# Layer-0 chunks 4 to 6 moved from fp32 matmuls to split float32r matmuls, with the high and low parts made on the Pool engine

A Trainium2 kernel in raw Bass, reviewed for correctness before it was run.

## The reference

~~~python
import numpy as np
import jax
import jax.numpy as jnp
def _softmax(x, axis=-1):
    return jax.nn.softmax(x, axis=axis)
def _gelu(x):
    return jax.nn.gelu(x, approximate=True)
def _silu(x):
    return jax.nn.silu(x)
def _sigmoid(x):
    return jax.nn.sigmoid(x)
def _layernorm(x, axis=-1, eps=1e-05):
    m = jnp.mean(x, axis=axis, keepdims=True)
    v = jnp.var(x, axis=axis, keepdims=True)
    return (x - m) / jnp.sqrt(v + eps)
def _scatter_add(tgt, idx, src, axis=0):
    return tgt.at[idx].add(src)
def _segment_sum(src, seg, n):
    return jax.ops.segment_sum(src, seg, n)
kernel_name = 'mk_dlrm_tower_d1_rec_r8_afcc7a'
def setup_inputs(seed: int=0):
    np.random.seed(seed)
    _w = jnp.asarray
    def _rec_inputs():
        import jax
        import jax.numpy as jnp
        _tk = jax.random.key(seed)
        dense_ctx = jax.random.normal(jax.random.fold_in(_tk, 190), (512, 16), jnp.float32)
        ids = jnp.stack([jax.random.randint(jax.random.fold_in(_tk, 200 + f), (512,), 0, v, jnp.int32) for f, v in enumerate([125000, 125000, 1250, 1250, 12500, 1000, 1250, 125000, 1000, 1000, 1000, 1250, 1250, 1250, 1250, 1250, 12500, 1000, 12500, 1000, 1250, 125000, 125000, 125000, 1250, 125000, 125000, 1000, 125000, 12500, 12500, 1000, 1250, 12500, 12500, 125000, 1250, 125000, 1250])], axis=1)
        tbl_0 = 0.05 * jax.random.normal(jax.random.fold_in(_tk, 500 + 0), (125000, 16), jnp.float32)
        tbl_1 = 0.05 * jax.random.normal(jax.random.fold_in(_tk, 500 + 1), (125000, 16), jnp.float32)
        tbl_2 = 0.05 * jax.random.normal(jax.random.fold_in(_tk, 500 + 2), (1250, 16), jnp.float32)
        tbl_3 = 0.05 * jax.random.normal(jax.random.fold_in(_tk, 500 + 3), (1250, 16), jnp.float32)
        tbl_4 = 0.05 * jax.random.normal(jax.random.fold_in(_tk, 500 + 4), (12500, 16), jnp.float32)
        tbl_5 = 0.05 * jax.random.normal(jax.random.fold_in(_tk, 500 + 5), (1000, 16), jnp.float32)
        tbl_6 = 0.05 * jax.random.normal(jax.random.fold_in(_tk, 500 + 6), (1250, 16), jnp.float32)
        tbl_7 = 0.05 * jax.random.normal(jax.random.fold_in(_tk, 500 + 7), (125000, 16), jnp.float32)
        tbl_8 = 0.05 * jax.random.normal(jax.random.fold_in(_tk, 500 + 8), (1000, 16), jnp.float32)
        tbl_9 = 0.05 * jax.random.normal(jax.random.fold_in(_tk, 500 + 9), (1000, 16), jnp.float32)
        tbl_10 = 0.05 * jax.random.normal(jax.random.fold_in(_tk, 500 + 10), (1000, 16), jnp.float32)
        tbl_11 = 0.05 * jax.random.normal(jax.random.fold_in(_tk, 500 + 11), (1250, 16), jnp.float32)
        tbl_12 = 0.05 * jax.random.normal(jax.random.fold_in(_tk, 500 + 12), (1250, 16), jnp.float32)
        tbl_13 = 0.05 * jax.random.normal(jax.random.fold_in(_tk, 500 + 13), (1250, 16), jnp.float32)
        tbl_14 = 0.05 * jax.random.normal(jax.random.fold_in(_tk, 500 + 14), (1250, 16), jnp.float32)
        tbl_15 = 0.05 * jax.random.normal(jax.random.fold_in(_tk, 500 + 15), (1250, 16), jnp.float32)
        tbl_16 = 0.05 * jax.random.normal(jax.random.fold_in(_tk, 500 + 16), (12500, 16), jnp.float32)
        tbl_17 = 0.05 * jax.random.normal(jax.random.fold_in(_tk, 500 + 17), (1000, 16), jnp.float32)
        tbl_18 = 0.05 * jax.random.normal(jax.random.fold_in(_tk, 500 + 18), (12500, 16), jnp.float32)
        tbl_19 = 0.05 * jax.random.normal(jax.random.fold_in(_tk, 500 + 19), (1000, 16), jnp.float32)
        tbl_20 = 0.05 * jax.random.normal(jax.random.fold_in(_tk, 500 + 20), (1250, 16), jnp.float32)
        tbl_21 = 0.05 * jax.random.normal(jax.random.fold_in(_tk, 500 + 21), (125000, 16), jnp.float32)
        tbl_22 = 0.05 * jax.random.normal(jax.random.fold_in(_tk, 500 + 22), (125000, 16), jnp.float32)
        tbl_23 = 0.05 * jax.random.normal(jax.random.fold_in(_tk, 500 + 23), (125000, 16), jnp.float32)
        tbl_24 = 0.05 * jax.random.normal(jax.random.fold_in(_tk, 500 + 24), (1250, 16), jnp.float32)
        tbl_25 = 0.05 * jax.random.normal(jax.random.fold_in(_tk, 500 + 25), (125000, 16), jnp.float32)
        tbl_26 = 0.05 * jax.random.normal(jax.random.fold_in(_tk, 500 + 26), (125000, 16), jnp.float32)
        tbl_27 = 0.05 * jax.random.normal(jax.random.fold_in(_tk, 500 + 27), (1000, 16), jnp.float32)
        tbl_28 = 0.05 * jax.random.normal(jax.random.fold_in(_tk, 500 + 28), (125000, 16), jnp.float32)
        tbl_29 = 0.05 * jax.random.normal(jax.random.fold_in(_tk, 500 + 29), (12500, 16), jnp.float32)
        tbl_30 = 0.05 * jax.random.normal(jax.random.fold_in(_tk, 500 + 30), (12500, 16), jnp.float32)
        tbl_31 = 0.05 * jax.random.normal(jax.random.fold_in(_tk, 500 + 31), (1000, 16), jnp.float32)
        tbl_32 = 0.05 * jax.random.normal(jax.random.fold_in(_tk, 500 + 32), (1250, 16), jnp.float32)
        tbl_33 = 0.05 * jax.random.normal(jax.random.fold_in(_tk, 500 + 33), (12500, 16), jnp.float32)
        tbl_34 = 0.05 * jax.random.normal(jax.random.fold_in(_tk, 500 + 34), (12500, 16), jnp.float32)
        tbl_35 = 0.05 * jax.random.normal(jax.random.fold_in(_tk, 500 + 35), (125000, 16), jnp.float32)
        tbl_36 = 0.05 * jax.random.normal(jax.random.fold_in(_tk, 500 + 36), (1250, 16), jnp.float32)
        tbl_37 = 0.05 * jax.random.normal(jax.random.fold_in(_tk, 500 + 37), (125000, 16), jnp.float32)
        tbl_38 = 0.05 * jax.random.normal(jax.random.fold_in(_tk, 500 + 38), (1250, 16), jnp.float32)
        _rk = jax.random.fold_in(_tk, 7)
        W_top1 = 0.05 * jax.random.normal(jax.random.fold_in(_tk, 801), (400, 512), jnp.float32)
        W_top2 = 0.0441942 * jax.random.normal(jax.random.fold_in(_tk, 802), (512, 256), jnp.float32)
        W_top3 = 0.0625 * jax.random.normal(jax.random.fold_in(_tk, 803), (256, 1), jnp.float32)
        b_top1 = jnp.zeros((512,), jnp.float32)
        b_top2 = jnp.zeros((256,), jnp.float32)
        return (dense_ctx, ids, tbl_0, tbl_1, tbl_2, tbl_3, tbl_4, tbl_5, tbl_6, tbl_7, tbl_8, tbl_9, tbl_10, tbl_11, tbl_12, tbl_13, tbl_14, tbl_15, tbl_16, tbl_17, tbl_18, tbl_19, tbl_20, tbl_21, tbl_22, tbl_23, tbl_24, tbl_25, tbl_26, tbl_27, tbl_28, tbl_29, tbl_30, tbl_31, tbl_32, tbl_33, tbl_34, tbl_35, tbl_36, tbl_37, tbl_38, W_top1, b_top1, W_top2, b_top2, W_top3)
    dense_ctx, ids, tbl_0, tbl_1, tbl_2, tbl_3, tbl_4, tbl_5, tbl_6, tbl_7, tbl_8, tbl_9, tbl_10, tbl_11, tbl_12, tbl_13, tbl_14, tbl_15, tbl_16, tbl_17, tbl_18, tbl_19, tbl_20, tbl_21, tbl_22, tbl_23, tbl_24, tbl_25, tbl_26, tbl_27, tbl_28, tbl_29, tbl_30, tbl_31, tbl_32, tbl_33, tbl_34, tbl_35, tbl_36, tbl_37, tbl_38, W_top1, b_top1, W_top2, b_top2, W_top3 = _rec_inputs()
    def _L0_rec_setup():
        import jax, jax.numpy as jnp
        import numpy as np
        B, F0, D = (512, 39, 16)
        CIN = [128, 128, 128]
        def _cin_layer(X0, Xi, W, b):
            H = W.shape[0]
            F0_, Fi = (X0.shape[1], Xi.shape[1])
            Wr = W.reshape(H, F0_, Fi)
            return jnp.einsum('hjk,bjd,bkd->bhd', Wr, X0, Xi) + b[None, :, None]
        key = jax.random.key(seed)
        ks = jax.random.split(key, 4)
        x = jax.random.normal(ks[0], (B, F0, D), dtype=jnp.float32)
        fields = [F0] + CIN
        inp = {'embedded_features': x}
        for i in range(len(CIN)):
            cin = F0 * fields[i]
            cout = fields[i + 1]
            kw = jax.random.fold_in(ks[1], i)
            inp[f'W{i}'] = jax.random.normal(kw, (cout, cin), dtype=jnp.float32) / np.sqrt(cin)
            inp[f'b{i}'] = jnp.zeros((cout,), dtype=jnp.float32)
        return inp
    _L0_rec_all = _L0_rec_setup()
    _L0_rec_in = {k: v for k, v in _L0_rec_all.items() if k in ('W0', 'b0', 'W1', 'b1', 'W2', 'b2')}
    del _L0_rec_all
    return {'dense_ctx': dense_ctx, 'ids': ids, 'tbl_0': tbl_0, 'tbl_1': tbl_1, 'tbl_2': tbl_2, 'tbl_3': tbl_3, 'tbl_4': tbl_4, 'tbl_5': tbl_5, 'tbl_6': tbl_6, 'tbl_7': tbl_7, 'tbl_8': tbl_8, 'tbl_9': tbl_9, 'tbl_10': tbl_10, 'tbl_11': tbl_11, 'tbl_12': tbl_12, 'tbl_13': tbl_13, 'tbl_14': tbl_14, 'tbl_15': tbl_15, 'tbl_16': tbl_16, 'tbl_17': tbl_17, 'tbl_18': tbl_18, 'tbl_19': tbl_19, 'tbl_20': tbl_20, 'tbl_21': tbl_21, 'tbl_22': tbl_22, 'tbl_23': tbl_23, 'tbl_24': tbl_24, 'tbl_25': tbl_25, 'tbl_26': tbl_26, 'tbl_27': tbl_27, 'tbl_28': tbl_28, 'tbl_29': tbl_29, 'tbl_30': tbl_30, 'tbl_31': tbl_31, 'tbl_32': tbl_32, 'tbl_33': tbl_33, 'tbl_34': tbl_34, 'tbl_35': tbl_35, 'tbl_36': tbl_36, 'tbl_37': tbl_37, 'tbl_38': tbl_38, 'W_top1': W_top1, 'b_top1': b_top1, 'W_top2': W_top2, 'b_top2': b_top2, 'W_top3': W_top3, 'L0_rec_W0': _L0_rec_in['W0'], 'L0_rec_b0': _L0_rec_in['b0'], 'L0_rec_W1': _L0_rec_in['W1'], 'L0_rec_b1': _L0_rec_in['b1'], 'L0_rec_W2': _L0_rec_in['W2'], 'L0_rec_b2': _L0_rec_in['b2']}
def reference(dense_ctx, ids, tbl_0, tbl_1, tbl_2, tbl_3, tbl_4, tbl_5, tbl_6, tbl_7, tbl_8, tbl_9, tbl_10, tbl_11, tbl_12, tbl_13, tbl_14, tbl_15, tbl_16, tbl_17, tbl_18, tbl_19, tbl_20, tbl_21, tbl_22, tbl_23, tbl_24, tbl_25, tbl_26, tbl_27, tbl_28, tbl_29, tbl_30, tbl_31, tbl_32, tbl_33, tbl_34, tbl_35, tbl_36, tbl_37, tbl_38, W_top1, b_top1, W_top2, b_top2, W_top3, L0_rec_W0, L0_rec_b0, L0_rec_W1, L0_rec_b1, L0_rec_W2, L0_rec_b2):
    import jax
    import jax.numpy as jnp
    def _L0_rec_ref(embedded_features, W0, b0, W1, b1, W2, b2):
        import jax, jax.numpy as jnp
        import numpy as np
        B, F0, D = (512, 39, 16)
        CIN = [128, 128, 128]
        def _cin_layer(X0, Xi, W, b):
            H = W.shape[0]
            F0_, Fi = (X0.shape[1], Xi.shape[1])
            Wr = W.reshape(H, F0_, Fi)
            return jnp.einsum('hjk,bjd,bkd->bhd', Wr, X0, Xi) + b[None, :, None]
        X0 = embedded_features
        Ws = [(W0, b0), (W1, b1), (W2, b2)]
        Xi = X0
        res = []
        for W, b in Ws:
            Xi = _cin_layer(X0, Xi, W, b)
            res.append(Xi.sum(axis=2))
        return jnp.concatenate(res, axis=1)
    e = jnp.stack([tbl_0[ids[:, 0]], tbl_1[ids[:, 1]], tbl_2[ids[:, 2]], tbl_3[ids[:, 3]], tbl_4[ids[:, 4]], tbl_5[ids[:, 5]], tbl_6[ids[:, 6]], tbl_7[ids[:, 7]], tbl_8[ids[:, 8]], tbl_9[ids[:, 9]], tbl_10[ids[:, 10]], tbl_11[ids[:, 11]], tbl_12[ids[:, 12]], tbl_13[ids[:, 13]], tbl_14[ids[:, 14]], tbl_15[ids[:, 15]], tbl_16[ids[:, 16]], tbl_17[ids[:, 17]], tbl_18[ids[:, 18]], tbl_19[ids[:, 19]], tbl_20[ids[:, 20]], tbl_21[ids[:, 21]], tbl_22[ids[:, 22]], tbl_23[ids[:, 23]], tbl_24[ids[:, 24]], tbl_25[ids[:, 25]], tbl_26[ids[:, 26]], tbl_27[ids[:, 27]], tbl_28[ids[:, 28]], tbl_29[ids[:, 29]], tbl_30[ids[:, 30]], tbl_31[ids[:, 31]], tbl_32[ids[:, 32]], tbl_33[ids[:, 33]], tbl_34[ids[:, 34]], tbl_35[ids[:, 35]], tbl_36[ids[:, 36]], tbl_37[ids[:, 37]], tbl_38[ids[:, 38]]], axis=1)
    z = _L0_rec_ref(e, L0_rec_W0, L0_rec_b0, L0_rec_W1, L0_rec_b1, L0_rec_W2, L0_rec_b2)
    z = z.reshape(z.shape[0], -1)
    h = jnp.concatenate([z, dense_ctx], axis=1)
    h = jnp.maximum(h @ W_top1 + b_top1, 0.0)
    h = jnp.maximum(h @ W_top2 + b_top2, 0.0)
    y = h @ W_top3
    return y
_drawn_inputs = setup_inputs
def setup_inputs(seed=0):
    import zlib
    import numpy as np
    out = dict(_drawn_inputs(seed))
    spreads = {'b_top1': (0.0, 0.1),
     'b_top2': (0.0, 0.1),
     'L0_rec_b0': (0.0, 0.1),
     'L0_rec_b1': (0.0, 0.1),
     'L0_rec_b2': (0.0, 0.1)}
    factors = {'tbl_0': 8.0,
     'tbl_1': 6.227,
     'tbl_2': 5.293,
     'tbl_3': 7.271,
     'tbl_4': 8.0,
     'tbl_5': 8.0,
     'tbl_6': 8.0,
     'tbl_7': 6.831,
     'tbl_8': 8.0,
     'tbl_9': 8.0,
     'tbl_10': 8.0,
     'tbl_11': 6.733,
     'tbl_12': 8.0,
     'tbl_13': 8.0,
     'tbl_14': 4.287,
     'tbl_15': 5.762,
     'tbl_16': 8.0,
     'tbl_17': 8.0,
     'tbl_18': 8.0,
     'tbl_19': 5.973,
     'tbl_20': 7.11,
     'tbl_21': 8.0,
     'tbl_22': 8.0,
     'tbl_23': 8.0,
     'tbl_24': 8.0,
     'tbl_25': 7.382,
     'tbl_26': 6.047,
     'tbl_27': 8.0,
     'tbl_28': 8.0,
     'tbl_29': 8.0,
     'tbl_30': 6.691,
     'tbl_31': 6.253,
     'tbl_32': 8.0,
     'tbl_33': 6.674,
     'tbl_34': 8.0,
     'tbl_35': 7.776,
     'tbl_36': 8.0,
     'tbl_37': 6.761,
     'tbl_38': 8.0,
     'L0_rec_W0': 3.219}
    for name, (base, spread) in spreads.items():
        noise = np.random.default_rng([zlib.crc32(name.encode()), seed]).standard_normal(out[name].shape)
        drawn = base * np.exp(spread * noise) if base else spread * noise
        out[name] = jnp.asarray(drawn.astype(out[name].dtype))
    for name, factor in factors.items():
        out[name] = (out[name] * factor).astype(out[name].dtype)
    return out
~~~

## The kernel before

This version passed the check below.

Parts that the change does not touch are left out, as marked.

~~~python
from contextlib import ExitStack
import concourse.bass as bass
from concourse import mybir
F32 = mybir.dt.float32
F32R = mybir.dt.float32r
I32 = mybir.dt.int32
ALU = mybir.AluOpType
ACT = mybir.ActivationFunctionType
AX = mybir.AxisListType
P = 128
BATCH, FIELDS, DIM, HID = 512, 39, 16, 128
CTX = 16
TOP1, TOP2 = 512, 256
TILE_B = P // DIM
TILES = 4
GROUP_B = TILE_B * TILES
GROUP_N = P * TILES
GROUPS = BATCH // GROUP_B
NT = GROUPS * TILES
QUARTERS = P // GROUP_B
PER_Q = -(-FIELDS // QUARTERS)
SHORT_Q = FIELDS - PER_Q * (QUARTERS - 1)
COLS = QUARTERS * PER_Q
REPS, CHUNKS = 3, 7
ROWS = REPS * FIELDS
LAST_ROWS = 2 * FIELDS
HALF = (FIELDS - 1) // 2
BANK_F = 4
BANKS = -(-FIELDS // BANK_F)
LAST_F = FIELDS - BANK_F * (BANKS - 1)
GRAM = FIELDS + 1
ACT_BANKS = (1, 2, 4, 5, 7, 8, 9)
DVE_BANKS = (0, 3, 6)
N_ACT, N_DVE = len(ACT_BANKS), len(DVE_BANKS)
ACT_RING, DVE_RING = 4, 2
RING = ACT_RING + DVE_RING
N_ACC = 2
BEGINS = DVE_BANKS[0:N_ACC]
PARTS = N_ACC * BANK_F + 1
DVE_ORDER = (("sum before", 8), ("scale", 0), ("sum before", 9), ("scale", 3), ("sum", 1), ("sum", 2),
             ("sum", 4), ("fold before", 0), ("scale", 6), ("sum", 5), ("sum", 7), ("sum", 6))
SUM_ORDER = (1, 2, 4, 5, 7, 6, 8, 9)
N_SUM = len(SUM_ORDER)
GRAM_AT = 3
GRAM_COPY_AT = 4
GATHERS_OF_TILE = (2, 4, 4, 0)
LAYER0_SLOTS = ((0, 4), (0, 9), (1, 4), (1, 8), (2, 4), (2, 9), (3, 4))
HIGH_SLOT = (3, 4)
FIRST_LAYER0_SLOTS = ((1, 8), (2, 0), (2, 2), (2, 5), (2, 8), (3, 1), (3, 4))
FIRST_DIMS_SLOT, FIRST_THREE_SLOT = (0, 9), (2, 3)
NEXT_TURN_SLOT, NEXT_COPY_SLOT = (0, 0), (0, 0)
NEXT_DIMS = 3
W2_FIRST = 5
W2_SLOTS = ((4, 6), (4, 9), (5, 6), (5, 9), (6, 9))
W2_PIECES = (0, 5, 10)
LOW_AT = 4
Z0_AT = 6
DIMS_SLOT = (0, 2)
THREE_SLOT = (2, 0)
TURN_SLOT = (2, 6)
COPY_SLOT = (2, 7)
WARM = 24
DIMS_TURN = 7
EARLY = 4
PLAIN = 8
SPLIT_RING = 4
CTX_AT = (0, 32, 64)
CTX_ROWS = CTX_AT[2] + CTX
H1_AT, H2_AT = 0, TOP1 // P
CTX_TURN_SLOT, CTX_COPY_SLOT = (1, 1), (1, 2)
def fields_of(m):
    return BANK_F if m < BANKS - 1 else LAST_F
def tower(nc, dense_ctx, ids, table, bases, W_top1, b_top1, W_top2, b_top2, W_top3,
          W0, b0, W1, b1, W2, b2, out):
    ctx = ExitStack()
    with ctx:
        def sb(name, shape, dt=F32):
            return ctx.enter_context(nc.sbuf_tensor(name, shape, dt))
        def pb(name):
            return ctx.enter_context(nc.psum_tensor(name, [P, 512], F32))
        def sem(name):
            return ctx.enter_context(nc.semaphore(name))
        ident = sb("ident", [P, P])
        mask = sb("mask", [P, TILE_B])
        ids_all = sb("ids_all", [P, GROUPS, PER_Q], I32)
        base = sb("base", [P, PER_Q], I32)
        idx = [sb(f"idx{u}", [P, PER_Q], I32) for u in range(2)]
        emb = [sb(f"emb{u}", [P, PER_Q, DIM]) for u in range(2)]
        embq = [sb(f"embq{u}", [P, DIM, PER_Q]) for u in range(2)]
        embt = sb("embt", [2 * GROUP_B, DIM, COLS])
        x0t = [sb(f"x0t{u}", [P, TILES, COLS]) for u in range(2)]
        x0a = sb("x0a", [P, TILES, COLS])
        x0t3 = sb("x0t3", [P, TILES, ROWS])
        x0r = sb("x0r", [ROWS, GROUP_N])
        late = sb("late", [P, CHUNKS * GROUP_N])
        x1h = [sb(f"x1h{u}", [P, GROUP_N], F32R) for u in range(2)]
        x1l = [sb(f"x1l{u}", [P, GROUP_N], F32R) for u in range(2)]
        w0t = sb("w0t", [ROWS, CHUNKS, HID])
        w1h = sb("w1h", [P, FIELDS * HID], F32R)
        w1l = sb("w1l", [P, FIELDS * HID], F32R)
# ... lines 101 to 104 left out
        bdiag = [sb(f"bdiag{u}", [P, TILE_B, GRAM]) for u in range(2)]
        spare = [sb(f"spare{i}", [P, BATCH], F32R) for i in range(8)]
        ctx_w = sb("ctx_w", [CTX_ROWS, TOP1], F32R)
        ctx_x = sb("ctx_x", [CTX_ROWS, BATCH], F32R)
        gram = sb("gram", [P, GRAM, BATCH])
        z0raw = sb("z0raw", [P, BATCH])
        b0c = sb("b0c", [P, 1])
        b2c = sb("b2c", [P, 1])
        b0s = sb("b0s", [P, 1])
        b2s = sb("b2s", [P, 1])
        wt3 = sb("wt3", [P, TOP2 // P])
        bt1 = sb("bt1", [P, TOP1 // P])
        bt2 = sb("bt2", [P, TOP2 // P])
        dctx = sb("dctx", [P, BATCH // P, CTX_ROWS])
        yrow = x0r[0:1, :]
        flat = gram[:, :, :].rearrange("p c b -> p (c b)")
        w1raw = flat[:, 0:FIELDS * HID]
        w0raw = flat[:, 10240:10240 + FIELDS * FIELDS]
        w0sym = flat[:, 12288:12288 + CHUNKS * ROWS]
        pairs = late[0:ROWS, :].rearrange("p (c n) -> p c n", c=CHUNKS)
        wt1 = late[:, 0:3 * TOP1].rearrange("p (c n) -> p c n", c=3)
        wt2 = late[:, 3 * TOP1:3 * TOP1 + TOP1 // P * TOP2].rearrange("p (c n) -> p c n", n=TOP2)
        wt1c = late[0:CTX_ROWS, 5 * GROUP_N:6 * GROUP_N]
        wt1h, wt1l = spare[0:3], spare[3:6]
        z1_at, z2_at = (slice(k * BATCH, (k + 1) * BATCH) for k in range(SPLIT_RING - 2, SPLIT_RING))
        zh = [spare[6][:, :], w1h[:, z1_at], w1h[:, z2_at]]
        zl = [spare[7][:, :], w1l[:, z1_at], w1l[:, z2_at]]
        h1 = [gram[:, H1_AT + c, :] for c in range(TOP1 // P)]
        h2 = [gram[:, H2_AT + c, :] for c in range(TOP2 // P)]
        shifted = [flat[:, 13312 + i * TILES * ROWS:13312 + (i + 1) * TILES * ROWS].rearrange("p (t r) -> p t r", t=TILES)
                   for i in range(4)]
        w2h, w2l = w1h, w1l
        gram_h = [b[:, :] for b in x1h] + [w1h[:, i * BATCH:(i + 1) * BATCH] for i in range(SPLIT_RING - 2)]
        gram_l = [b[:, :] for b in x1l] + [w1l[:, i * BATCH:(i + 1) * BATCH] for i in range(SPLIT_RING - 2)]
        x0d = nc.dram_tensor("x0_scratch", [2, 2 * FIELDS, GROUP_N], F32, kind="Internal").ap()
        yb = [pb(f"yb{i}") for i in range(RING)]
        ya, yd = yb[0:ACT_RING], yb[ACT_RING:RING]
        p0 = pb("p0")
        pq = pb("pq")
        ids_in = sem("ids_in")
        ids_rest = sem("ids_rest")
        idx_ready = sem("idx_ready")
        gathered = [sem(f"gathered{u}") for u in range(2)]
        embq_ready = sem("embq_ready")
        embt_in = sem("embt_in")
        w0_in = sem("w0_in")
        w1_in = sem("w1_in")
        w2_in = [sem(f"w2_in{h}") for h in range(len(W2_PIECES) - 1)]
        w2_turned = sem("w2_turned")
        w2_back = sem("w2_back")
# ... lines 155 to 161 left out
        w_turned = sem("w_turned")
        w_hi = sem("w_hi")
        w_lo = sem("w_lo")
        sp_waited = sem("sp_waited")
# ... lines 166 to 171 left out
        rolled_in = [sem(f"rolled_in{h}") for h in range(2)]
        pairs_ready = sem("pairs_ready")
        l0_done = sem("l0_done")
        x1h_ready = sem("x1h_ready")
        x1l_ready = sem("x1l_ready")
        z0_ready = sem("z0_ready")
        bank_ready = sem("bank_ready")
        act_scaled = sem("act_scaled")
        dve_scaled = sem("dve_scaled")
        summed = sem("summed")
        x2_ready = sem("x2_ready")
        bdiag_ready = sem("bdiag_ready")
        gram_done = sem("gram_done")
        gram_copied = sem("gram_copied")
        w2_high = sem("w2_high")
        w2_low = sem("w2_low")
        gram_high = sem("gram_high")
        gram_low = sem("gram_low")
        gram_used = sem("gram_used")
        z2_done = sem("z2_done")
        late_clear = sem("late_clear")
        dense_split = sem("dense_split")
        ctx_in = sem("ctx_in")
        ctx_turned = sem("ctx_turned")
        ctx_high = sem("ctx_high")
        ctx_low = sem("ctx_low")
        z0_biased = sem("z0_biased")
        z_high = sem("z_high")
        z_low = sem("z_low")
        z2_low = sem("z2_low")
        bias_ready = sem("bias_ready")
        h1_done = sem("h1_done")
        h1_ready = sem("h1_ready")
        h2_done = sem("h2_done")
        h2_ready = sem("h2_ready")
        y_done = sem("y_done")
        y_ready = sem("y_ready")
        y_out = sem("y_out")
        def y_bank(t, m):
            if m in ACT_BANKS:
                return ya[(t * N_ACT + ACT_BANKS.index(m)) % ACT_RING]
            return yd[(t * N_DVE + DVE_BANKS.index(m)) % DVE_RING]
        def sums_by(T, m):
            return T * N_SUM + SUM_ORDER.index(m) + 1
        def at_least(T, n):
            return not isinstance(T, int) or T >= n
        W_BANKS = -(-FIELDS // 4)
        W0_BANKS = -(-CHUNKS // 4)
        TURNS = W0_BANKS + W_BANKS + W2_FIRST
        def w2_columns(b0, b1):
            return slice(4 * b0 * HID, min(4 * b1, FIELDS) * HID)
        def w2_piece(b):
            return sum(b >= cut for cut in W2_PIECES[1:])
        def w2_before(T, m):
            return sum(slot < (T, m) for slot in W2_SLOTS)
        def split_weights(b):
            j = PLAIN + 4 * b
            return j * HID, min(j + 4, FIELDS) * HID
        W2_SPLITS = -(-(FIELDS - PLAIN) // 4)
        w2flat = w2t[:, :, :].rearrange("p j h -> p (j h)")
# ... lines 232 to 241 left out
        def _(sp):
# ... lines 243 to 252 left out
            def store_fields(g, u):
                sp.wait_ge(x0r_ready, g + 1)
                sp.dma_start(x0d[u, :, :], x0r[0:2 * FIELDS, :]).then_inc(x0d_out, 16)
            def load_rolled(g, u):
                sp.wait_ge(x0d_out, g * 16)
                for h, (c0, c1) in enumerate(((0, EARLY), (EARLY, CHUNKS))):
                    if h == 1 and at_least(g, 1):
                        sp.wait_ge(l0_done, g)
                    for q in range(REPS):
                        n = c1 - c0 - (1 if q == REPS - 1 and c1 == CHUNKS else 0)
                        first = x0d[u, c0 + CHUNKS * q:c0 + CHUNKS * q + FIELDS, :]
                        row = first.ap[0][0]
                        src = bass.AP(first.tensor, first.offset, [[row, FIELDS], [row, n], [1, GROUP_N]])
                        sp.dma_start(pairs[q * FIELDS:(q + 1) * FIELDS, c0:c0 + n, :], src).then_inc(rolled_in[h], 16)
            def early_columns(g, u):
                if at_least(g, 1):
# ... lines 269 to 312 left out
            period(GROUPS - 2, 0, 1)
            sp.wait_ge(l0_done, GROUPS)
            sp.dma_start(wt1, W_top1[0:3 * P, :].rearrange("(c p) n -> p c n", p=P)).then_inc(dense_in, 16)
            sp.wait_ge(late_clear, 1)
# ... lines 317 to 323 left out
        def _(pool):
# ... lines 325 to 355 left out
            for u in range(2):
# ... lines 357 to 360 left out
                for i in range(PER_Q):
                    if u == 1:
                        pool.wait_ge(w_hi, W0_BANKS + W_BANKS - PER_Q + i + 1)
                    gather(u, i)
            pool.wait_ge(embq_ready, 1)
            rows_of(2, 0)
            pool.wait_ge(idx_ready, 2 * 3)
            for i in range(PER_Q):
                if i < CHUNKS:
                    pool.wait_ge(pairs_ready, i + 1)
                gather(0, i)
            def spread(g, t, u):
                T = g * TILES + t
                if t == 0:
                    pool.wait_ge(x0t_in[u], (g + 2 - u) * (8 * TILES))
                if at_least(T, 2):
                    pool.wait_ge(gram_done, T - 1)
                pool.tensor_tensor(bdiag[t % 2][:, :, 0:FIELDS],
                                   mask[:, :, None].to_broadcast([P, TILE_B, FIELDS]),
                                   x0t[u][:, t, None, 0:FIELDS].to_broadcast([P, TILE_B, FIELDS]),
                                   ALU.mult).then_inc(bdiag_ready, 1)
            def pair_chunk(g, c):
                rows = ROWS if c < CHUNKS - 1 else LAST_ROWS
                if c == 0:
                    pool.wait_ge(x0r_ready, g + 1)
                if c in (0, EARLY):
                    pool.wait_ge(rolled_in[c // EARLY], g * (16 * REPS))
                pool.tensor_tensor(pairs[0:rows, c, :], pairs[0:rows, c, :], x0r[0:rows, :],
                                   ALU.mult).then_inc(pairs_ready, 1)
            def period(g, u, after):
                todo = list(range(PER_Q)) if after > 2 else []
                for t in range(TILES):
                    if t == 0 and after > 2:
                        pool.wait_ge(embq_ready, g + 2)
                        rows_of(g + 3, 1 - u)
                        pool.wait_ge(idx_ready, 2 * (g + 4))
                    spread(g, t, u)
                    for i in range(GATHERS_OF_TILE[t]):
                        if todo:
                            gather(1 - u, todo.pop(0))
                    if t == 0 and after > 0:
                        for c in range(EARLY, CHUNKS):
                            pair_chunk(g + 1, c)
                    if t == TILES - 1 and after > 1:
                        for c in range(EARLY):
                            pair_chunk(g + 2, c)
            for c in range(EARLY):
                pair_chunk(1, c)
            period(0, 0, 3)
            with pool.Fori(0, GROUPS // 2 - 2) as it:
                period(it * 2 + 1, 1, 3)
                period(it * 2 + 2, 0, 3)
            period(GROUPS - 3, 1, 2)
            period(GROUPS - 2, 0, 1)
            pool.wait_ge(l0_done, GROUPS)
            pool.memset(wt1c, 0.0).then_inc(late_clear, 1)
            def split_dense(t):
                if t == 0:
                    pool.wait_ge(dense_in, 16 * 5)
                    for c in range(3):
                        pool.tensor_copy(wt1h[c][:, :], wt1[:, c, :]).then_inc(dense_split, 1)
                if t == 1:
                    pool.wait_ge(dense_split, 3)
                    for c in range(3):
                        pool.tensor_tensor(wt1l[c][:, :], wt1[:, c, :], wt1h[c][:, :].bitcast(F32),
                                           ALU.subtract).then_inc(dense_split, 1)
                if t == 2:
                    low = slice(CTX_AT[2], CTX_AT[2] + CTX)
                    pool.wait_ge(late_clear, 1)
                    pool.tensor_copy(ctx_w[:, :], wt1c).then_inc(dense_split, 1)
                    pool.wait_ge(dense_split, 7)
                    pool.tensor_tensor(ctx_w[low, :], wt1c[low, :], ctx_w[low, :].bitcast(F32), ALU.subtract).then_inc(dense_split, 1)
                    pool.wait_ge(dense_split, 8)
            for t in range(TILES):
                spread(GROUPS - 1, t, 1)
                split_dense(t)
            pool.wait_ge(z_high, 1)
            pool.tensor_tensor(zl[0], z0raw[:, :], zh[0].bitcast(F32), ALU.subtract).then_inc(z_low, 1)
            for b in range(W2_SPLITS):
                lo, hi = split_weights(b)
                pool.wait_ge(w2_high, b + 1)
                pool.tensor_tensor(w2l[:, lo:hi], w2flat[:, lo:hi], w2h[:, lo:hi].bitcast(F32),
                                   ALU.subtract).then_inc(w2_low, 1)
            pool.wait_ge(z_high, 2)
            pool.tensor_tensor(zl[1], gram[:, FIELDS, :], zh[1].bitcast(F32), ALU.subtract).then_inc(z_low, 1)
        @block.scalar
        def _(act):
# ... lines 448 to 453 left out
            def copy_weights(n):
                act.wait_ge(w_turned, n + 1)
                if n < W0_BANKS:
                    for i in range(4 * n, min(4 * n + 4, CHUNKS)):
                        rows = ROWS if i < CHUNKS - 1 else LAST_ROWS
                        op = act.activation(w0t[0:rows, i, :], yb[n % RING][0:rows, (i % 4) * HID:(i % 4 + 1) * HID], ACT.Copy)
                    op.then_inc(w_hi, 1)
                else:
                    j = 4 * (n - W0_BANKS)
                    w = min(4, FIELDS - j) * HID
                    act.activation(w1h[:, j * HID:j * HID + w], yb[n % RING][:, 0:w], ACT.Copy).then_inc(w_hi, 1)
            def copy_fields(g):
                act.wait_ge(x0_turned, g + 1)
                if at_least(g, 1):
                    act.wait_ge(pairs_ready, g * CHUNKS)
                act.activation(x0r[:, :], pq[0:ROWS, :], ACT.Copy).then_inc(x0r_ready, 1)
            def dims_outside(g, half_g, u):
                act.wait_ge(gathered[u], (half_g + 1) * (16 * PER_Q))
# ... lines 472 to 482 left out
            def shift_fields(c):
# ... lines 484 to 488 left out
                if c >= len(shifted):
                    act.wait_ge(shifted_turned, c - len(shifted) + 1)
                act.activation(shifted[c % len(shifted)][:, :, 0:reps * FIELDS].rearrange("p t (r j) -> p t r j", r=reps),
                               bass.AP(first.tensor, first.offset, [rows, tiles, [CHUNKS, reps], cols]),
# ... lines 493 to 497 left out
            def high_part(g, u):
                act.wait_ge(l0_done, g + 1)
                if at_least(g, 2):
                    act.wait_ge(bank_ready, (g - 1) * (TILES * BANKS))
                act.activation(x1h[u][:, :], p0[:, :], ACT.Identity, bias=b0c[:, :]).then_inc(x1h_ready, 1)
            def copy_gram(T):
                act.wait_ge(gram_done, T + 1)
# ... lines 505 to 507 left out
            def scale(g, t, u, m):
                T = g * TILES + t
# ... lines 510 to 518 left out
            def period(g, half_g, u, more):
                for t in range(TILES):
                    T = g * TILES + t
                    for m in range(BANKS):
# ... lines 523 to 538 left out
                        if more == 0 and (t, m) == CTX_COPY_SLOT:
                            act.wait_ge(ctx_turned, 1)
                            act.activation(ctx_x[:, :], p0[0:CTX_ROWS, :], ACT.Copy).then_inc(ctx_high, 1)
                        if more == 0 and (t, m) == THREE_SLOT:
                            act.wait_ge(z0_ready, GROUPS)
# ... lines 544 to 603 left out
            act.wait_ge(z2_done, 1)
            act.activation(zh[2], p0[:, :], ACT.Identity, bias=b2s[:, :]).then_inc(z_high, 1)
            for c in range(TOP1 // P):
                act.wait_ge(h1_done, c + 1)
# ... lines 608 to 611 left out
            act.wait_ge(y_done, 1)
            act.activation(yrow, p0[0:1, :], ACT.Copy).then_inc(y_ready, 1)
        @block.vector
        def _(dve):
# ... lines 616 to 628 left out
            def low_weights(n):
# ... lines 630 to 632 left out
                if n >= W0_BANKS + W_BANKS:
                    dve.tensor_copy(w2flat[:, j * HID:j * HID + w], yb[n % RING][:, 0:w]).then_inc(w_lo, 1)
                    return
                dve.wait_ge(w_hi, n + 1)
                dve.tensor_tensor(w1l[:, j * HID:j * HID + w], yb[n % RING][:, 0:w],
                                  w1h[:, j * HID:j * HID + w].bitcast(F32), ALU.subtract).then_inc(w_lo, 1)
            def low_part(g, u):
                dve.wait_ge(x1h_ready, g + 1)
                dve.scalar_tensor_tensor(out=x1l[u][:, :], in0=p0[:, :], scalar=b0c[:, :],
                                         in1=x1h[u][:, :].bitcast(F32), op0=ALU.add,
                                         op1=ALU.subtract).then_inc(x1l_ready, 1)
            def sum_dims(g):
                dve.wait_ge(l0_done, g + 1)
                dve.tensor_reduce(z0raw[:, bass.ds(g * GROUP_B, GROUP_B)],
                                  p0[:, :].rearrange("p (b d) -> p b d", d=DIM), AX.X,
# ... lines 648 to 650 left out
            def scale(g, t, u, m):
                T = g * TILES + t
# ... lines 653 to 656 left out
                if m in BEGINS:
# ... lines 658 to 660 left out
                    dve.tensor_tensor(acc[t % 2][:, :, at:at + BANK_F], parts(y, BANK_F),
                                      x0t[u][:, t, None, BANK_F * m:BANK_F * (m + 1)].to_broadcast([P, HID, BANK_F]),
                                      ALU.mult).then_inc(dve_scaled, 1)
                    return
                y = y[:, :].rearrange("p (j h) -> p j h", h=HID)
                dve.tensor_tensor(y, y, x0t[u][:, t, BANK_F * m:BANK_F * (m + 1), None].to_broadcast([P, BANK_F, HID]),
                                  ALU.mult).then_inc(dve_scaled, 1)
            def add_bank(T, t, m):
                n = fields_of(m)
# ... lines 670 to 674 left out
                if m in ACT_BANKS:
                    dve.wait_ge(act_scaled, T * N_ACT + ACT_BANKS.index(m) + 1)
                else:
                    dve.wait_ge(dve_scaled, T * N_DVE + DVE_BANKS.index(m) + 1)
                at = BANK_F * (k % N_ACC)
                part = acc[t % 2][:, :, at:at + n]
# ... lines 681 to 686 left out
            def period(g, u, more):
                for t in range(TILES):
                    T = g * TILES + t
                    for kind, m in DVE_ORDER:
# ... lines 691 to 703 left out
                        if not more and t == 1 and (kind, m) == ("sum", LOW_AT):
                            low = slice(CTX_AT[1], CTX_AT[1] + CTX)
                            dve.wait_ge(ctx_high, 1)
                            dve.tensor_tensor(ctx_x[low, :], p0[low, :], ctx_x[low, :].bitcast(F32),
                                              ALU.subtract).then_inc(ctx_low, 1)
            for n in range(W0_BANKS, TURNS):
                low_weights(n)
            dve.wait_ge(x0r_ready, 1)
            for c in range(CHUNKS):
                rows = ROWS if c < CHUNKS - 1 else LAST_ROWS
                dve.wait_ge(shifted_turned, c + 1)
                dve.tensor_tensor(pairs[0:rows, c, :], yb[(TURNS + c) % RING][0:rows, :], x0r[0:rows, :],
                                  ALU.mult).then_inc(pairs_ready, 1)
            low_part(0, 0)
            sum_dims(0)
# ... lines 719 to 730 left out
            for i in range(FIELDS - PLAIN):
# ... lines 732 to 735 left out
                dve.tensor_tensor(gram_l[r], gram[:, PLAIN + i, :], gram_h[r].bitcast(F32),
                                  ALU.subtract).then_inc(gram_low, 1)
            dve.wait_ge(z_high, 3)
            dve.scalar_tensor_tensor(out=zl[2], in0=p0[:, :], scalar=b2s[:, :], in1=zh[2].bitcast(F32),
                                     op0=ALU.add, op1=ALU.subtract).then_inc(z2_low, 1)
        @block.tensor
        def _(pe):
            pe.wait_ge(consts, 9)
            pe.wait_ge(w0_sym, 2 * HALF + 1)
            def wait_bank(n):
                if n < W0_BANKS + RING:
                    if n >= RING:
                        pe.wait_ge(w_hi, n - RING + 1)
                else:
                    pe.wait_ge(w_lo, n - RING - W0_BANKS + 1)
            def turn_weights(n):
                if n >= RING:
# ... lines 753 to 757 left out
                if n < W0_BANKS:
                    for i in range(4 * n, min(4 * n + 4, CHUNKS)):
                        rows = ROWS if i < CHUNKS - 1 else LAST_ROWS
                        op = pe.transpose(yb[n % RING][0:rows, (i % 4) * HID:(i % 4 + 1) * HID],
                                          w0sym[:, i * ROWS:i * ROWS + rows], ident[:, :])
                else:
                    raw = w1raw if n < W0_BANKS + W_BANKS else w2flat
                    j0 = 4 * ((n - W0_BANKS) % W_BANKS)
                    for j in range(j0, min(j0 + 4, FIELDS)):
                        op = pe.transpose(yb[n % RING][:, (j - j0) * HID:(j - j0 + 1) * HID],
                                          raw[:, j * HID:(j + 1) * HID], ident[:, :])
                op.then_inc(w_turned, 1)
            def turn_fields(g):
                pe.wait_ge(x0t3_ready, g + 1)
                if at_least(g, 1):
                    pe.wait_ge(x0r_ready, g)
                if at_least(g, 2):
                    pe.wait_ge(gram_copied, (g - 1) * TILES - 3)
                if isinstance(g, int) and g in (2, 3) and w2_before((g - 2) * TILES + TURN_SLOT[0], TURN_SLOT[1]):
                    pe.wait_ge(w2_back, w2_before((g - 2) * TILES + TURN_SLOT[0], TURN_SLOT[1]))
                for t in range(TILES):
                    op = pe.transpose(pq[0:ROWS, t * P:(t + 1) * P], x0t3[:, t, :], ident[:, :])
                op.then_inc(x0_turned, 1)
            def turn_shifted(c):
                rows = ROWS if c < CHUNKS - 1 else LAST_ROWS
                y = yb[(TURNS + c) % RING]
                pe.wait_ge(shifted_ready, c + 1)
                if c < RING:
                    pe.wait_ge(w_lo, TURNS + c - RING - W0_BANKS + 1)
                else:
                    pe.wait_ge(pairs_ready, c - RING + 1)
                for t in range(TILES):
                    op = pe.transpose(y[0:rows, t * P:(t + 1) * P], shifted[c % len(shifted)][:, t, 0:rows], ident[:, :])
                op.then_inc(shifted_turned, 1)
            def turn_w2(T, m, b):
                pe.wait_ge(w2_in[w2_piece(b)], 16)
                pe.wait_ge(gram_copied, T - 1 if m >= GRAM_AT else T - 2)
                pe.wait_ge(x0r_ready, 2 + sum((k, TURN_SLOT) < (T // TILES, (T % TILES, m)) for k in range(2)))
                if b > W2_FIRST:
                    pe.wait_ge(w2_back, b - W2_FIRST)
                for j in range(4 * b, min(4 * b + 4, FIELDS)):
                    op = pe.transpose(pq[:, (j % 4) * HID:(j % 4 + 1) * HID], w2t[:, j, :], ident[:, :])
                op.then_inc(w2_turned, 1)
            def layer0(g, c):
                if c == 0 and at_least(g, 1):
                    pe.wait_ge(x1h_ready, g)
                    pe.wait_ge(x1l_ready, g)
                    pe.wait_ge(z0_ready, g)
                rows = ROWS if c < CHUNKS - 1 else LAST_ROWS
                pe.wait_ge(pairs_ready, g * CHUNKS + c + 1)
                op = pe.matmul(p0[:, :], w0t[0:rows, c, :], pairs[0:rows, c, :],
                               start=(c == 0), stop=(c == CHUNKS - 1))
                if c == CHUNKS - 1:
                    op.then_inc(l0_done, 1)
            def gram_product(T, p, turned):
                pe.wait_ge(x2_ready, T + 1)
                pe.wait_ge(bdiag_ready, T + 1)
                if at_least(T, 1):
                    pe.wait_ge(gram_copied, T)
                pe.wait_ge(x0r_ready, turned)
                pe.matmul(pq[:, 0:TILE_B * GRAM], x2[p][:, :], bdiag[p][:, :, :].rearrange("p b c -> p (b c)"),
                          start=True, stop=True).then_inc(gram_done, 1)
            def bank_free(T, m):
                if m in BEGINS:
                    pe.wait_ge(dve_scaled, T * N_DVE + BEGINS.index(m) + 1)
                else:
                    pe.wait_ge(summed, sums_by(T, m))
            def layer1_bank(g, t, u, m, low=None):
                T = g * TILES + t
                of, ring = (ACT_BANKS, ACT_RING) if m in ACT_BANKS else (DVE_BANKS, DVE_RING)
                k = of.index(m)
                if k >= ring:
                    bank_free(T, of[k - ring])
                elif at_least(T, 1):
                    bank_free(T - 1, of[k - ring])
                y = y_bank(t, m)
                w = fields_of(m) * HID
                at = BANK_F * m * HID
                cols = slice(t * P, (t + 1) * P)
                hi, lo = x1h[u][:, cols], x1l[u][:, cols]
                pe.matmul(y[:, 0:w], hi, w1h[:, at:at + w], start=True, stop=False)
                pe.matmul(y[:, 0:w], hi, w1l[:, at:at + w], start=False, stop=False)
                if low is not None:
                    pe.wait_ge(x1l_ready, low)
                pe.matmul(y[:, 0:w], lo, w1h[:, at:at + w], start=False,
                          stop=True).then_inc(bank_ready, 1)
            def period(g, u, more):
                pe.wait_ge(x1h_ready, g + 1)
                for t in range(TILES):
                    T = g * TILES + t
                    for m in range(BANKS):
                        layer1_bank(g, t, u, m, g + 1 if (t, m) == (0, 0) else None)
                        if m == GRAM_AT and isinstance(T, int) and T < 2 * TILES and w2_before(T, m):
                            pe.wait_ge(w2_back, w2_before(T, m))
                        if m == GRAM_AT and at_least(T, 2):
                            gram_product(T - 2, t % 2, GROUPS if more < 2 else g + 2 if t < 3 else g + 3)
                        if (t, m) == TURN_SLOT and more > 1:
                            turn_fields(g + 2)
                        if (t, m) == CTX_TURN_SLOT and more == 0:
                            pe.wait_ge(ctx_in, 16 * 3)
                            pe.wait_ge(z0_ready, GROUPS)
                            for c in range(BATCH // P):
                                op = pe.transpose(p0[0:CTX_ROWS, c * P:(c + 1) * P], dctx[:, c, :], ident[:, :])
                            op.then_inc(ctx_turned, 1)
                        first = isinstance(g, int) and g == 0
                        if first and (t, m) == NEXT_TURN_SLOT:
                            turn_fields(1)
                        slots = FIRST_LAYER0_SLOTS if first else LAYER0_SLOTS
                        if (t, m) in slots and more > 0:
                            layer0(g + 1, slots.index((t, m)))
                        if isinstance(g, int) and (T, m) in W2_SLOTS:
                            turn_w2(T, m, W2_FIRST + W2_SLOTS.index((T, m)))
            for n in range(TURNS):
                turn_weights(n)
            for i in range(WARM):
                pe.transpose(p0[:, 0:P], ident[:, :], ident[:, :])
            pe.wait_ge(w_hi, W0_BANKS)
            turn_fields(0)
            turn_shifted(0)
            turn_shifted(1)
            for c in range(CHUNKS):
                layer0(0, c)
                if c + 2 < CHUNKS:
                    turn_shifted(c + 2)
            pe.wait_ge(w_hi, W0_BANKS + W_BANKS)
            pe.wait_ge(w_lo, TURNS - W0_BANKS)
            period(0, 0, 2)
            period(1, 1, 2)
            with pe.Fori(1, GROUPS // 2 - 1) as it:
                period(it * 2, 0, 2)
                period(it * 2 + 1, 1, 2)
            period(GROUPS - 2, 0, 1)
            period(GROUPS - 1, 1, 0)
            gram_product(NT - 2, 0, GROUPS)
            def layer2_plain(h):
                cols = slice(h * BATCH // 2, (h + 1) * BATCH // 2)
                for j in range(PLAIN):
                    pe.matmul(p0[:, cols], w2t[:, j, :], gram[:, j, cols], start=(h == 0 and j == 0), stop=False)
            pe.wait_ge(ctx_low, 1)
            pe.wait_ge(gram_copied, NT // 2)
            layer2_plain(0)
            gram_product(NT - 1, 1, GROUPS)
            pe.wait_ge(gram_copied, NT)
            layer2_plain(1)
            for i in range(FIELDS - PLAIN):
                r, j = i % SPLIT_RING, PLAIN + i
                w = slice(j * HID, (j + 1) * HID)
                pe.wait_ge(w2_high, i // 4 + 1)
                pe.wait_ge(gram_high, i + 1)
                pe.matmul(p0[:, :], w2h[:, w], gram_h[r], start=False, stop=False)
                pe.wait_ge(w2_low, i // 4 + 1)
                pe.matmul(p0[:, :], w2l[:, w], gram_h[r], start=False, stop=False)
                pe.wait_ge(gram_low, i + 1)
                op = pe.matmul(p0[:, :], w2h[:, w], gram_l[r], start=False, stop=(j == FIELDS - 1))
                op.then_inc(z2_done if j == FIELDS - 1 else gram_used, 1)
            pe.wait_ge(z_high, 2)
# ... lines 914 to 916 left out
            for c in range(TOP1 // P):
                cols = slice(c * P, (c + 1) * P)
                for k in range(2):
                    pe.matmul(yb[c][:, :], wt1h[k][:, cols], zh[k], start=(k == 0), stop=False)
                    pe.matmul(yb[c][:, :], wt1l[k][:, cols], zh[k], start=False, stop=False)
                    pe.wait_ge(z_low, k + 1)
                    pe.matmul(yb[c][:, :], wt1h[k][:, cols], zl[k], start=False, stop=False)
                pe.matmul(yb[c][:, :], ctx_w[:, cols], ctx_x[:, :], start=False, stop=False)
            pe.wait_ge(z_high, 3)
            for c in range(TOP1 // P):
                cols = slice(c * P, (c + 1) * P)
                pe.matmul(yb[c][:, :], wt1h[2][:, cols], zh[2], start=False, stop=False)
                pe.matmul(yb[c][:, :], wt1l[2][:, cols], zh[2], start=False, stop=False)
            pe.wait_ge(z2_low, 1)
            pe.wait_ge(dense_in, 16 * 5)
            for c in range(TOP1 // P):
                pe.matmul(yb[c][:, :], wt1h[2][:, c * P:(c + 1) * P], zl[2], start=False,
                          stop=True).then_inc(h1_done, 1)
            for c in range(TOP1 // P):
# ... lines 936 to 945 left out
_REST = ["W_top1", "b_top1", "W_top2", "b_top2", "W_top3", "L0_rec_W0", "L0_rec_b0",
         "L0_rec_W1", "L0_rec_b1", "L0_rec_W2", "L0_rec_b2"]
def kernel(**inputs):
# ... lines 949 to 966 left out
    for name in ["dense_ctx", "ids", "table", "bases"] + _REST:
        a = _np.ascontiguousarray(laid[name] if name in laid else inputs[name])
        arrays[f"in_{name}_dram"] = a
        aps[name] = nc.dram_tensor(f"in_{name}_dram", a.shape, _mybir.dt.from_np(a.dtype),
                                   kind="ExternalInput").ap()
    out = nc.dram_tensor("out_0_dram", (BATCH, 1), _mybir.dt.float32, kind="ExternalOutput").ap()
# ... lines 973 to 976 left out
~~~

## The change

From group 2 on, the last three layer-0 chunks are multiplied as float32r high and low parts: high×high, low-weight×high and high-weight×low, in place of one fp32 matmul per chunk. Pool splits the weights once into `w0h` and `w0l`. For each chunk it then writes a rounded product into `pair_h`, the full product into `pairs`, and their difference into `pair_l`. The buffers are the `spare` tensors, which the dense tower needs only after the last layer-0 product. The aim is to take TensorE time off layer 0 at the same accuracy.

~~~diff
--- before.py
+++ after.py
@@ -61,8 +61,10 @@
 COPY_SLOT = (2, 7)
 WARM = 24
 DIMS_TURN = 7
 EARLY = 4
+HALVED = (4, 5, 6)
+HALF_RING = 3
 PLAIN = 8
 SPLIT_RING = 4
 CTX_AT = (0, 32, 64)
 CTX_ROWS = CTX_AT[2] + CTX
@@ -126,8 +128,10 @@
         wt2 = late[:, 3 * TOP1:3 * TOP1 + TOP1 // P * TOP2].rearrange("p (c n) -> p c n", n=TOP2)
         wt1c = late[0:CTX_ROWS, 5 * GROUP_N:6 * GROUP_N]
         wt1h, wt1l = spare[0:3], spare[3:6]
         z1_at, z2_at = (slice(k * BATCH, (k + 1) * BATCH) for k in range(SPLIT_RING - 2, SPLIT_RING))
+        pair_h, pair_l = spare[0:HALF_RING], spare[HALF_RING:2 * HALF_RING]
+        w0h, w0l = (spare[i][0:ROWS, 0:len(HALVED) * HID] for i in (6, 7))
         zh = [spare[6][:, :], w1h[:, z1_at], w1h[:, z2_at]]
         zl = [spare[7][:, :], w1l[:, z1_at], w1l[:, z2_at]]
         h1 = [gram[:, H1_AT + c, :] for c in range(TOP1 // P)]
         h2 = [gram[:, H2_AT + c, :] for c in range(TOP2 // P)]
@@ -199,8 +203,12 @@
         z_high = sem("z_high")
         z_low = sem("z_low")
         z2_low = sem("z2_low")
         bias_ready = sem("bias_ready")
+        w0_split = sem("w0_split")
+        pair_high = sem("pair_high")
+        pair_low = sem("pair_low")
+        half_used = sem("half_used")
         h1_done = sem("h1_done")
         h1_ready = sem("h1_ready")
         h2_done = sem("h2_done")
         h2_ready = sem("h2_ready")
@@ -384,10 +392,24 @@
                 if c == 0:
                     pool.wait_ge(x0r_ready, g + 1)
                 if c in (0, EARLY):
                     pool.wait_ge(rolled_in[c // EARLY], g * (16 * REPS))
+                if c not in HALVED or not at_least(g, 2):
+                    pool.tensor_tensor(pairs[0:rows, c, :], pairs[0:rows, c, :], x0r[0:rows, :],
+                                       ALU.mult).then_inc(pairs_ready, 1)
+                    return
+                k = HALVED.index(c)
+                r = k % HALF_RING
+                if k >= HALF_RING:
+                    pool.wait_ge(half_used, (g - 2) * (len(HALVED) - HALF_RING) + k - HALF_RING + 1)
+                pool.tensor_tensor(pair_h[r][0:rows, :], pairs[0:rows, c, :], x0r[0:rows, :],
+                                   ALU.mult).then_inc(pair_high, 1)
                 pool.tensor_tensor(pairs[0:rows, c, :], pairs[0:rows, c, :], x0r[0:rows, :],
                                    ALU.mult).then_inc(pairs_ready, 1)
+                pool.wait_ge(pair_high, (g - 2) * len(HALVED) + k + 1)
+                pool.wait_ge(pairs_ready, g * CHUNKS + c + 1)
+                pool.tensor_tensor(pair_l[r][0:rows, :], pairs[0:rows, c, :], pair_h[r][0:rows, :].bitcast(F32),
+                                   ALU.subtract).then_inc(pair_low, 1)
             def period(g, u, after):
                 todo = list(range(PER_Q)) if after > 2 else []
                 for t in range(TILES):
                     if t == 0 and after > 2:
@@ -403,8 +425,13 @@
                             pair_chunk(g + 1, c)
                     if t == TILES - 1 and after > 1:
                         for c in range(EARLY):
                             pair_chunk(g + 2, c)
+            halved = w0t[:, HALVED[0]:HALVED[-1] + 1, :].rearrange("p c h -> p (c h)")
+            pool.wait_ge(w_hi, W0_BANKS)
+            pool.tensor_copy(w0h, halved).then_inc(w0_split, 1)
+            pool.wait_ge(w0_split, 1)
+            pool.tensor_tensor(w0l, halved, w0h.bitcast(F32), ALU.subtract).then_inc(w0_split, 1)
             for c in range(EARLY):
                 pair_chunk(1, c)
             period(0, 0, 3)
             with pool.Fori(0, GROUPS // 2 - 2) as it:
@@ -803,8 +830,21 @@
                     pe.wait_ge(x1h_ready, g)
                     pe.wait_ge(x1l_ready, g)
                     pe.wait_ge(z0_ready, g)
                 rows = ROWS if c < CHUNKS - 1 else LAST_ROWS
+                if c in HALVED and at_least(g, 2):
+                    k = HALVED.index(c)
+                    r = k % HALF_RING
+                    w = slice(k * HID, (k + 1) * HID)
+                    pe.wait_ge(pair_low, (g - 2) * len(HALVED) + k + 1)
+                    pe.matmul(p0[:, :], w0h[0:rows, w], pair_h[r][0:rows, :], start=False, stop=False)
+                    pe.matmul(p0[:, :], w0l[0:rows, w], pair_h[r][0:rows, :], start=False, stop=False)
+                    op = pe.matmul(p0[:, :], w0h[0:rows, w], pair_l[r][0:rows, :], start=False, stop=(c == CHUNKS - 1))
+                    if c == CHUNKS - 1:
+                        op.then_inc(l0_done, 1)
+                    elif k < len(HALVED) - HALF_RING:
+                        op.then_inc(half_used, 1)
+                    return
                 pe.wait_ge(pairs_ready, g * CHUNKS + c + 1)
                 op = pe.matmul(p0[:, :], w0t[0:rows, c, :], pairs[0:rows, c, :],
                                start=(c == 0), stop=(c == CHUNKS - 1))
                 if c == CHUNKS - 1:
@@ -881,8 +921,9 @@
                     turn_shifted(c + 2)
             pe.wait_ge(w_hi, W0_BANKS + W_BANKS)
             pe.wait_ge(w_lo, TURNS - W0_BANKS)
             period(0, 0, 2)
+            pe.wait_ge(w0_split, 2)
             period(1, 1, 2)
             with pe.Fori(1, GROUPS // 2 - 1) as it:
                 period(it * 2, 0, 2)
                 period(it * 2 + 1, 1, 2)
~~~

## The check

The check is the build for the chip, then a run in the instruction-level simulator with its race detector on. The run must end, and the outputs must be finite and agree with the reference within bounds. The ways it can end:

A. it passes
B. a data race: two accesses to the same memory (SBUF, PSUM or DRAM) that nothing orders, a PSUM bank conflict among them
C. a semaphore race: a wait that different increments can meet, or an increment or clear that is not ordered with a wait and can change what the wait sees
D. deadlock or hang: instructions wait on each other for ever, whether the build finds the cycle, the simulator stops, or the run times out
E. NaN or inf turns up in an output or on the way
F. wrong values: finite, but they differ from the reference by more than the check allows
G. a read of memory that was never written or still holds another tile's data, or an access out of bounds
H. the build refuses the kernel: no space, an operand or instruction that the hardware rules do not allow, or a check of the builder such as low-precision accumulation
I. the chip stops the program with an error

## The review, before the run

**Reads of written memory (least trust).** The new set-up takes `halved = w0t[:, HALVED[0]:HALVED[-1] + 1, :]`, which is all 117 partitions of chunks 4, 5 and 6. ACT fills `w0t` in `copy_weights` with `rows = ROWS if i < CHUNKS - 1 else LAST_ROWS`, so chunk 6 receives only partitions 0 to 77.

Every earlier reader respected that: `layer0` uses `w0t[0:rows, c, :]` with `rows` = 78 for chunk 6. The new `pool.tensor_copy(w0h, halved)` does not. It reads `w0t[78:117, 6, :]`, 39 partitions by 128 floats, which no shown line writes. `w0t` is a tensor of its own, so no alias fills it, and the old code had no reason to clear it.

The simulator holds NaN there. The copy moves NaN into `w0h[78:117, 256:384]`, and the subtract makes NaN in `w0l`. PE reads only `w0h[0:rows, w]`, so the result would survive. A simulator that stops at the read, or at a NaN on the way, stops here before any halved matmul. A memset of `w0t` in the omitted set-up lines would close this.

**Ring of pair buffers.** `HALVED` has three entries and `HALF_RING` is 3, so `r = k` and `half_used` is neither waited on nor incremented. Reuse across groups is ordered another way:
- `load_rolled` waits `sp.wait_ge(l0_done, g)` before the late chunks.
- Pool waits `rolled_in[1]` at `c == EARLY`.
- So all PE reads of group g-1 precede the writes of group g. Safe.

**`pairs` overwritten by DMA.** Pool's subtract is now its last reader. PE waits `pair_low` for all three chunks before the matmul that increments `l0_done`, and SP waits on that. Safe.

**`x0r`.** The extra multiply reads it before the multiply that increments `pairs_ready`. Both are on one in-order engine, and ACT waits `pairs_ready` before rewriting. Safe.

**Same-engine order on Pool.** The subtract waits for both `pair_high` and `pairs_ready`, so both read-after-writes are covered. The in-place multiply overwrites `pairs` right after the high multiply reads it, with no wait. Each Pool core owns its partitions and runs its instructions in order, so this write-after-read should hold; it leaves a small doubt.

**Counts.**
- Pool takes the halved path for g = 2 to 15: `Fori(0, 6)` gives g+1 = 2 to 13, and the two tail periods give 14 and 15.
- PE takes it for 2 in `period(1, 1, 2)`, 3 to 14 in its `Fori(1, 7)`, and 15 in the tail.
- `pair_high` and `pair_low` each reach 42, and `(g - 2) * 3 + k + 1` matches at every trip.
- `pairs_ready` still rises by 7 per group in the old order.

**Weights.** `pool.wait_ge(w_hi, W0_BANKS)` waits for 2, both W0 copies. PE waits `w0_split` for 2 before group 2's layer 0. Order is safe.

**Aliases of `spare`.** Pool writes `wt1h` and `wt1l` after `pool.wait_ge(l0_done, GROUPS)`. ACT's visible wait for `z0_ready` at `GROUPS` implies `l0_done` at 16; the exact `zh[0]` write is not shown. `zl[0]` follows `z_high`. Safe as far as visible.

**Deadlock.** Pool's new waits are on its own earlier work or on `w_hi`, which the gathers already waited past. PE's new `pair_low` waits are on chunks that Pool makes at t = 0 of the same period, before PE's slots from (2, 4) on, and its `w0_split` wait is on the split that Pool makes before its first period. No cycle.

**PSUM.** `p0` opens with `start=True` at chunk 0, and the later matmuls accumulate. Mixing fp32 and float32r in one group already happens in layer 2. `stop` and `l0_done` fall on the last matmul of chunk 6.

**Build.** Pool copies and subtracts into float32r already exist in `split_dense`. K = 117 or 78 is the old row count, and `p (c h)` is contiguous.

**Numerics.** The dropped low×low term is small, and the same split is used in layers 1 and 2.

Chances: A 17%, B 6%, C 1%, D 2%, E 27%, F 2%, G 42%, H 2%, I 1%.

Forecast: G.

## The result

The version read memory that it had not written, or went out of bounds.

~~~text
RuntimeError: Attempt to read data for sbuf tensor w0t (id: 27) accessed memory that's partially uninitialized
~~~

## The repair

A later version passed the same check. Against the failing version:

~~~diff
--- before.py
+++ after.py
@@ -420,23 +420,25 @@
                     for i in range(GATHERS_OF_TILE[t]):
                         if todo:
                             gather(1 - u, todo.pop(0))
                     if t == 0 and after > 0:
                         for c in range(EARLY, CHUNKS):
                             pair_chunk(g + 1, c)
                     if t == TILES - 1 and after > 1:
                         for c in range(EARLY):
                             pair_chunk(g + 2, c)
-            halved = w0t[:, HALVED[0]:HALVED[-1] + 1, :].rearrange("p c h -> p (c h)")
             pool.wait_ge(w_hi, W0_BANKS)
-            pool.tensor_copy(w0h, halved).then_inc(w0_split, 1)
-            pool.wait_ge(w0_split, 1)
-            pool.tensor_tensor(w0l, halved, w0h.bitcast(F32), ALU.subtract).then_inc(w0_split, 1)
+            for rows, c0, c1 in ((ROWS, HALVED[0], CHUNKS - 1), (LAST_ROWS, CHUNKS - 1, CHUNKS)):
+                of = w0t[0:rows, c0:c1, :].rearrange("p c h -> p (c h)")
+                w = slice((c0 - HALVED[0]) * HID, (c1 - HALVED[0]) * HID)
+                pool.tensor_copy(w0h[0:rows, w], of).then_inc(w0_split, 1)
+                pool.wait_ge(w0_split, 1 if rows == ROWS else 3)
+                pool.tensor_tensor(w0l[0:rows, w], of, w0h[0:rows, w].bitcast(F32), ALU.subtract).then_inc(w0_split, 1)
             for c in range(EARLY):
                 pair_chunk(1, c)
             period(0, 0, 3)
             with pool.Fori(0, GROUPS // 2 - 2) as it:
                 period(it * 2 + 1, 1, 3)
                 period(it * 2 + 2, 0, 3)
             period(GROUPS - 3, 1, 2)
             period(GROUPS - 2, 0, 1)
             pool.wait_ge(l0_done, GROUPS)
@@ -916,19 +918,19 @@
             turn_shifted(0)
             turn_shifted(1)
             for c in range(CHUNKS):
                 layer0(0, c)
                 if c + 2 < CHUNKS:
                     turn_shifted(c + 2)
             pe.wait_ge(w_hi, W0_BANKS + W_BANKS)
             pe.wait_ge(w_lo, TURNS - W0_BANKS)
             period(0, 0, 2)
-            pe.wait_ge(w0_split, 2)
+            pe.wait_ge(w0_split, 4)
             period(1, 1, 2)
             with pe.Fori(1, GROUPS // 2 - 1) as it:
                 period(it * 2, 0, 2)
                 period(it * 2 + 1, 1, 2)
             period(GROUPS - 2, 0, 1)
             period(GROUPS - 1, 1, 0)
             gram_product(NT - 2, 0, GROUPS)
             def layer2_plain(h):
                 cols = slice(h * BATCH // 2, (h + 1) * BATCH // 2)
~~~

## Which parts matter

Each of these was run through the same check:

- only the part of the repair at lines 429 to 433 (from `halved = w0t[:, HALVED[0]:HALVED[-1] + 1, :].rearrange("p c h -> p (c `) of the failing version: passed the check
- only the part of the repair at lines 925 to 925 (from `pe.wait_ge(w0_split, 2)`) of the failing version: read memory that it had not written, or went out of bounds, as before

## Why

**The fault.** Pool's new set-up takes its weights from

`halved = w0t[:, HALVED[0]:HALVED[-1] + 1, :].rearrange("p c h -> p (c h)")`

`w0t` is declared as `sb("w0t", [ROWS, CHUNKS, HID])`. With `REPS` 3 and `FIELDS` 39, `ROWS` is 117 and `LAST_ROWS` is 78. `HALVED` is (4, 5, 6), so `halved` covers 117 partitions of chunks 4, 5 and 6.

ACT fills `w0t` in `copy_weights`, with `rows = ROWS if i < CHUNKS - 1 else LAST_ROWS` and a destination of `w0t[0:rows, i, :]`. `W0_BANKS` is 2. The second bank covers chunks 4, 5 and 6, which receive 117, 117 and 78 rows. Partitions 78 to 116 of chunk 6 are therefore never written: 39 partitions of 128 floats each.

**How the message comes about.** `pool.wait_ge(w_hi, W0_BANKS)` is met once both weight banks have been copied, so the order is right and waiting longer would not help. `pool.tensor_copy(w0h, halved)` then reads the full rectangle: all 384 columns are written on partitions 0 to 77, and only the first 256 on partitions 78 to 116. That fits "partially uninitialized" on tensor `w0t`.

The message does not name the instruction. Two new instructions read `halved`, the copy and the subtract, and the copy comes first. PE's own read of `w0t[0:rows, c, :]` is unchanged and passed before.

**What the repair does.** The Pool part, at lines 429 to 433, replaces the rectangle with two strips. The first has 117 rows of chunks 4 and 5 and goes to columns 0 to 255. The second has 78 rows of chunk 6 and goes to columns 256 to 383. Each strip reads exactly what ACT wrote. Run alone, this part passed the check, so it is the cure.

It is a true cure and does not merely quiet the checker, because the unwritten bytes are no longer read. Partitions 78 to 116 of columns 256 to 383 in `w0h` and `w0l` now stay unwritten by the split. That is harmless, since PE reads `w0h[0:rows, w]` and `w0l[0:rows, w]` with 78 rows for chunk 6.

The other part raises PE's wait from `pe.wait_ge(w0_split, 2)` to 4. Run alone, it failed as before, so it has no part in the fault. Without the Pool part only two increments of `w0_split` exist, so a wait for 4 could never be met; the read error came first, and a hang there was not run.

With the Pool part there are four increments: copy, subtract, copy, subtract. A wait for 2 then names only the first strip. The check still passed with it. A likely reason is that PE waits on `pair_low` for chunk 6 as well, and Pool issues that increment after both strips. The runs do not show which ordering the race detector accepted. The value 4 states the dependency directly and is the better line to keep.

Clearing `w0t` before ACT's copies would also remove the unwritten bytes (not run).

## On a chip

Little harm is to be expected on a chip: the stray bytes would be copied into partitions 78 to 116 of `w0h`, the subtract's result from them would go to the same partitions of `w0l`, and PE reads only 78 rows of chunk 6. This rests on the code's `w0h[0:rows, w]` and `w0l[0:rows, w]`; no chip run is shown.

## The review in hindsight

The review named the cause and chose the right letter. The deciding step was to compare the full-height read in `halved` with the writer's row count: "so chunk 6 receives only partitions 0 to 77". It then checked that earlier readers respected the limit, that no alias fills the gap, and that PE's use of 78 rows would keep the bad values out of the result. That last step ruled out wrong output as the likely symptom and left the read itself, or a NaN on the way, as the failure.

It kept 27% on NaN. The code alone does not show whether the checker stops at the read or at the value, so some doubt between the two was fair. It also rightly left open a memset in the omitted lines; the run shows that nothing had filled those bytes. Its counts of `pair_high`, `pair_low` and the group trips hold against the printed loops.

## What to carry to other kernels

When a change adds a bulk copy or cast over a tensor that was so far read in pieces, compare the new rectangle with the rows and columns each writer fills, the shorter last piece above all. A correct semaphore wait shows that the writers have finished, not that they covered every byte. Here a read of unwritten bytes failed the check although no value made from them reaches an output, so split the pass along the writer's own bounds.
